# Attention phase: probability-times-value product produced already transposed, with the softmax denominator from a separate ones operand and the PE turn step removed

A Trainium2 kernel in raw Bass, reviewed for correctness before it was run.

## The reference

~~~python
import numpy as np
import jax
import jax.numpy as jnp
def _softmax(x, axis=-1):
    return jax.nn.softmax(x, axis=axis)
def _gelu(x):
    return jax.nn.gelu(x, approximate=True)
def _silu(x):
    return jax.nn.silu(x)
def _sigmoid(x):
    return jax.nn.sigmoid(x)
def _layernorm(x, axis=-1, eps=1e-05):
    m = jnp.mean(x, axis=axis, keepdims=True)
    v = jnp.var(x, axis=axis, keepdims=True)
    return (x - m) / jnp.sqrt(v + eps)
def _scatter_add(tgt, idx, src, axis=0):
    return tgt.at[idx].add(src)
def _segment_sum(src, seg, n):
    return jax.ops.segment_sum(src, seg, n)
kernel_name = 'mk_sandwich_d1_jaxref_r2_dba93c'
def setup_inputs(seed: int=0):
    np.random.seed(seed)
    _w = jnp.asarray
    def _L0_attn_setup():
        import math
        import jax, jax.numpy as jnp
        import numpy as np
        B, S, D, H = (2, 1024, 512, 16)
        HD = D // H
        key = jax.random.key(seed)
        k1, k2, k3 = jax.random.split(key, 3)
        h = jax.random.normal(k1, (B, S, D), dtype=jnp.float32)
        Wqvk = jax.random.normal(k2, (D, 3 * D), dtype=jnp.float32) * (1.0 / math.sqrt(D))
        Wo = jax.random.normal(k3, (D, D), dtype=jnp.float32) * (1.0 / math.sqrt(D))
        return {'h': h, 'Wqvk': Wqvk, 'Wo': Wo}
    _L0_attn_in = _L0_attn_setup()
    def _L0_ffn_setup():
        import jax, jax.numpy as jnp
        import numpy as np
        B, S, D_MODEL, D_FF = (4, 1024, 512, 2048)
        def _quantum_transform(hidden, theta, w_real, w_imag):
            imag = w_imag * jnp.sin(theta + hidden * 0.1)
            quantum_phase = jnp.cos(theta) * w_real + jnp.sin(theta) * w_imag
            return hidden + quantum_phase * imag * 0.1
        key = jax.random.key(seed)
        ks = jax.random.split(key, 8)
        return {'x': jax.random.normal(ks[0], (B, S, D_MODEL), dtype=jnp.float32), 'W1': jax.random.normal(ks[1], (D_MODEL, D_FF), dtype=jnp.float32) * (1.0 / np.sqrt(D_MODEL)), 'b1': jnp.zeros((D_FF,), dtype=jnp.float32), 'quantum_phases': jax.random.normal(ks[2], (D_FF,), dtype=jnp.float32) * (2.0 * np.pi), 'quantum_weights_real': jax.random.normal(ks[3], (D_FF,), dtype=jnp.float32) * 0.1, 'quantum_weights_imag': jax.random.normal(ks[4], (D_FF,), dtype=jnp.float32) * 0.1, 'W2': jax.random.normal(ks[5], (D_FF, D_MODEL), dtype=jnp.float32) * (1.0 / np.sqrt(D_FF)), 'b2': jnp.zeros((D_MODEL,), dtype=jnp.float32)}
    _L0_ffn_in = _L0_ffn_setup()
    _d = {'L0_attn_h': _L0_attn_in['h'], 'L0_attn_Wqvk': _L0_attn_in['Wqvk'], 'L0_attn_Wo': _L0_attn_in['Wo'], 'L0_ffn_W1': _L0_ffn_in['W1'], 'L0_ffn_b1': _L0_ffn_in['b1'], 'L0_ffn_quantum_phases': _L0_ffn_in['quantum_phases'], 'L0_ffn_quantum_weights_real': _L0_ffn_in['quantum_weights_real'], 'L0_ffn_quantum_weights_imag': _L0_ffn_in['quantum_weights_imag'], 'L0_ffn_W2': _L0_ffn_in['W2'], 'L0_ffn_b2': _L0_ffn_in['b2']}
    _x0 = _d['L0_attn_h']
    _d['L0_attn_h'] = jax.random.normal(jax.random.fold_in(jax.random.key(seed), 1), (8, 1024, 512), dtype=_x0.dtype)
    del _x0
    return _d
def reference(L0_attn_h, L0_attn_Wqvk, L0_attn_Wo, L0_ffn_W1, L0_ffn_b1, L0_ffn_quantum_phases, L0_ffn_quantum_weights_real, L0_ffn_quantum_weights_imag, L0_ffn_W2, L0_ffn_b2):
    def _L0_attn_ref(h, Wqvk, Wo):
        import math
        import jax, jax.numpy as jnp
        import numpy as np
        B, S, D, H = (2, 1024, 512, 16)
        HD = D // H
        b, s, d = h.shape
        qvk = (h @ Wqvk).reshape(b, s, 3, H, HD)
        q, v, k = (qvk[:, :, 0], qvk[:, :, 1], qvk[:, :, 2])
        scores = jnp.einsum('bshi,bthi->bsth', q, k)
        mask = jnp.where(jnp.arange(s)[None, :] > jnp.arange(s)[:, None], jnp.float32(-jnp.inf), jnp.float32(0.0))
        scores = scores + mask[None, :, :, None]
        scores = scores / math.sqrt(d)
        weights = jax.nn.softmax(scores, axis=2)
        wv = jnp.einsum('bsth,bthi->bshi', weights, v).reshape(b, s, d)
        return wv @ Wo
    def _L0_ffn_ref(x, W1, b1, quantum_phases, quantum_weights_real, quantum_weights_imag, W2, b2):
        import jax, jax.numpy as jnp
        import numpy as np
        B, S, D_MODEL, D_FF = (4, 1024, 512, 2048)
        def _quantum_transform(hidden, theta, w_real, w_imag):
            imag = w_imag * jnp.sin(theta + hidden * 0.1)
            quantum_phase = jnp.cos(theta) * w_real + jnp.sin(theta) * w_imag
            return hidden + quantum_phase * imag * 0.1
        hidden = jnp.einsum('bsd,df->bsf', x, W1) + b1
        q = _quantum_transform(hidden, quantum_phases, quantum_weights_real, quantum_weights_imag)
        act = jax.nn.relu(q)
        return jnp.einsum('bsf,fd->bsd', act, W2) + b2
    x = L0_attn_h
    x = x + _layernorm(_L0_attn_ref(_layernorm(x, axis=-1), L0_attn_Wqvk, L0_attn_Wo), axis=-1)
    x = x + _layernorm(_L0_ffn_ref(_layernorm(x, axis=-1), L0_ffn_W1, L0_ffn_b1, L0_ffn_quantum_phases, L0_ffn_quantum_weights_real, L0_ffn_quantum_weights_imag, L0_ffn_W2, L0_ffn_b2), axis=-1)
    return x
_drawn_inputs = setup_inputs
def setup_inputs(seed=0):
    import zlib
    import numpy as np
    out = dict(_drawn_inputs(seed))
    spreads = {'L0_ffn_b1': (0.0, 0.1), 'L0_ffn_b2': (0.0, 0.1)}
    factors = {'L0_ffn_quantum_phases': 8.0,
     'L0_ffn_quantum_weights_real': 39.4,
     'L0_ffn_quantum_weights_imag': 8.0}
    for name, (base, spread) in spreads.items():
        noise = np.random.default_rng([zlib.crc32(name.encode()), seed]).standard_normal(out[name].shape)
        drawn = base * np.exp(spread * noise) if base else spread * noise
        out[name] = jnp.asarray(drawn.astype(out[name].dtype))
    for name, factor in factors.items():
        out[name] = (out[name] * factor).astype(out[name].dtype)
    return out
~~~

## The kernel before

This version passed the check below.

Parts that the change does not touch are left out, as marked.

~~~python
import math
from contextlib import ExitStack
import concourse.bass as bass
from concourse import mybir
F32 = mybir.dt.float32
F32R = mybir.dt.float32r
BF16 = mybir.dt.bfloat16
F16 = mybir.dt.float16
I32 = mybir.dt.int32
ALU = mybir.AluOpType
ACT = mybir.ActivationFunctionType
AX_X = mybir.AxisListType.X
P = 128
BATCH, SEQ, D = 8, 1024, 512
HEADS, HD = 16, 32
FF = 2048
CH = 512
TPC = CH // P
KT = D // P
CPB = SEQ // CH
NCH = BATCH * CPB
HPG = P // HD
GROUPS = HEADS // HPG
EPS = 1e-5
VP = 2
VF = HD + 1
VH = VP * VF
VROW = HEADS * VH
START = 1
MASKED = -1e30
PASSES = ((0, 0), (0, 1), (1, 0))
XS, WS, QS = 32.0, 4096.0, 2.0 ** -14
EXPONENT = 0x7F800000
TINY = 2.0 ** -60
def power_of_two_steps(dve, then, amax, top, top_turned, row, top_row, top_spread, spread, pow2, scale):
# ... lines 36 to 42 left out
    then(dve.reciprocal(scale, pow2))
def identity_matrix(pool, tile, sem, before=0):
    pool.memset(tile, 0.0).then_inc(sem, 1)
    pool.wait_ge(sem, before + 1)
    pool.affine_select(out=tile, in_=tile, compare_op=ALU.not_equal, fill=1.0, base=0,
                       pattern=[[-1, P]], channel_multiplier=1).then_inc(sem, 1)
def qkv_phase(nc, x, w_qvk, q_pow2, q_scale, qk_parts, v_parts):
    MM = 12
    QK = 8
    BANKS = 6
    STAGE = 4
    SCHED = [("mm", m) for m in range(6)] + [("tr", 0), ("mm", 6), ("tr", 1), ("mm", 7), ("tr", 2), ("mm", 8),
                                             ("tr", 3), ("mm", 9), ("mm", 10), ("mm", 11)]
    ctx = ExitStack()
    with ctx:
        def sb(name, shape, dt=F32):
            return ctx.enter_context(nc.sbuf_tensor(name, shape, dt))
        def sem(name):
            return ctx.enter_context(nc.semaphore("q_" + name))
# ... lines 62 to 79 left out
        pt = ctx.enter_context(nc.psum_tensor("q_pt", [P, 2, CH], F32))
        pm = ctx.enter_context(nc.psum_tensor("q_pm", [P, BANKS, CH], F32))
# ... lines 82 to 93 left out
        with nc.Block() as block:
            @block.sync
            def _(sp):
                def load(n, e):
                    sp.dma_start(xin[:, e], x_v[n]).then_inc(x_loaded[e], 16)
                def store(i, e):
# ... lines 100 to 105 left out
                    sp.dma_start(v_parts[i].rearrange("(c t p) f -> c p t f", p=P, t=TPC)[e],
                                 vstage[:, :, :, :, :].rearrange("p t h a f -> p t (h a f)")).then_inc(v_stored, 16)
                for s in (*stored, v_stored):
                    sp.sem_inc(s, START)
# ... lines 110 to 124 left out
            def _(pool):
                def rstd_of(n, e):
                    pool.wait_ge(mv_done, n + 1)
                    pool.tensor_tensor(ve[:, e], mv[:, e, :, 1], eps[:, :], ALU.add).then_inc(ve_done, 1)
                    pool.wait_ge(ve_done, n + 1)
                    pool.tensor_tensor(rstd[:, e], ve[:, e], half[:, :], ALU.pow).then_inc(rstd_done, 1)
                pool.memset(half[:, :], -0.5).then_inc(const, 1)
                pool.memset(eps[:, :], EPS).then_inc(const, 1)
                identity_matrix(pool, ident[:, :], const, 2)
                pool.memset(ones[:, :], 1.0).then_inc(const, 1)
                pool.wait_ge(const, 5)
                rstd_of(0, 0)
                pool.memset(vstage[:, :, :, 0, HD:VF], 1.0).then_inc(const, 1)
                pool.memset(vstage[:, :, :, 1:VP, HD:VF], 0.0).then_inc(const, 1)
                with pool.Fori(0, BATCH - 1) as i:
                    for e in range(2):
                        rstd_of(2 * i + e + 1, 1 - e)
                rstd_of(NCH - 1, 1)
            @block.vector
            def _(dve):
                steps = [0]
                def then(ins):
                    steps[0] += 1
                    ins.then_inc(vec_step, 1)
                    dve.wait_ge(vec_step, steps[0])
                def ln_stats(n, e, turn):
                    dve.wait_ge(x_loaded[e], 16 * turn)
                    for t in range(TPC):
                        last = dve.bn_stats(stats[:, e, t, :], xin[:, e, t, :])
# ... lines 154 to 165 left out
                def transposed_lo(n, e, k):
                    dve.wait_ge(tr_hi, KT * n + k + 1)
                    dve.scalar_tensor_tensor(xT[:, e, 1, k, :], pt[:, k % 2, :], XS, xT[:, e, 0, k, :], ALU.mult,
                                             ALU.subtract).then_inc(tr_lo, 1)
                def chunk(i, e, last):
                    n = 2 * i + e
# ... lines 172 to 199 left out
                for k in range(KT):
                    dve.wait_ge(w_hi, k + 1)
                    dve.scalar_tensor_tensor(w[:, 1, k, :], raw[:, k, :], q_scale, w[:, 0, k, :], ALU.mult,
                                             ALU.subtract).then_inc(w_lo, 1)
                    transposed_lo(0, 0, k)
                with dve.Fori(0, BATCH - 1) as i:
# ... lines 206 to 245 left out
            def _(pe):
                def transposes(n, e, k, first=False):
                    if not (first and k < 2):
                        pe.wait_ge(tr_lo, KT * n + k - 1)
# ... lines 250 to 278 left out
                pe.wait_ge(const, 5)
                pe.transpose(pm[0:1, 0, 0:P], top[:, :], ident[:, :]).then_inc(top_turned, 1)
                pe.wait_ge(vec_step, KT + 2)
                pe.matmul(pm[:, 1, 0:2], ones[:, :], top_row[:, :].to_broadcast([1, 2]), start=True, stop=True
                          ).then_inc(top_spread, 1)
                for k in range(2, KT):
                    transposes(0, 0, k, first=True)
                pe.wait_ge(const, 7)
                pe.wait_ge(w_lo, KT)
                with pe.Fori(0, BATCH - 1) as i:
                    for e in range(2):
                        chunk(i, e, False)
                for e in range(2):
                    chunk(BATCH - 1, e, e == 1)
QT = SEQ // P
QC = 256
TQ = QC // P
NC = SEQ // QC
STEPS = [(c, j) for c in range(NC) for j in range(TQ * (c + 1))]
NS = len(STEPS)
LAST_OF_C = [max(k for k, (c, _j) in enumerate(STEPS) if c == cc) for cc in range(NC)]
UNITS = GROUPS
# ... lines 301 to 303 left out
        for half in range(i // TPC + 1):
            n = min((i + 1) * P - half * CH, CH)
            per = CH // n
            out += [(i, half, list(range(h, h + per)), n) for h in range(0, HPG, per)]
    return out
LAG = 6
TURN_AT = [k + LAG + 2 for k in LAST_OF_C]
PIECES = score_pieces()
PIECES_AT = dict(enumerate((3, 3, 3, 2, 2, 2, 1, 2, 2, 3, 2, 2, 2, 2, 2, 3, 2)))
MAX_AT = 17
V_FREE_AT = LAG + 1
Q_FREE_AT = LAST_OF_C[CH // QC - 1] + 1
K_FREE_AT = max(k for k, (_c, j) in enumerate(STEPS) if j < TPC) + 1
WO_AT = list(range(10, 10 + 4 * QT, 4))
WO_AT_LAST = [10, 12, 14, 16, 19, 21, 28, 30]
WO_SMALL, WO_NORM, WO_ADD, WO_STORE = 1, 2, 3, 4
TAIL = WO_AT_LAST[-1] + WO_STORE + 1 - NS
assert sum(PIECES_AT.values()) == len(PIECES)
FIRST_OF_SECOND = next(m for m, (i, _half, _heads, _n) in enumerate(PIECES) if i >= TPC)
class Stage:
    def __init__(self, before, this, after):
        self.before, self.this, self.after = before, this, after
        self.wo_at = (WO_AT if after else WO_AT_LAST, WO_AT if this else WO_AT_LAST)
        self.slots = [(u, k) for u in range(UNITS if this else 1) for k in range(NS if this else TAIL)]
        self.work = self.shared_work()
    def earlier(self, u, k, lag):
        s = u * NS + k - lag
        if s < 0:
# ... lines 332 to 340 left out
    def shared_work(self):
        out = []
        for u, k in self.slots:
            if self.this and (u < UNITS - 1 or self.after):
                n = sum(PIECES_AT.get(kk, 0) for kk in range(k))
                out += [(u, k, "piece", u + 1, m) for m in range(n, n + PIECES_AT.get(k, 0))]
                if k == MAX_AT:
                    out.append((u, k, "max", u + 1, 0))
            for c, at in enumerate(TURN_AT):
                e = self.earlier(u, k, at)
                if e and e[1] == 0:
                    out.append((u, k, "turn", e[0], c))
            out += [(u, k, "wo", b, m) for b, m in self.tiles(u, k, 0)]
        return out
    def at(self, u, k):
        return [(n, what, unit, m) for n, (uu, kk, what, unit, m) in enumerate(self.work) if (uu, kk) == (u, k)]
FIRST, MIDDLE, LAST, DRAIN = Stage(False, True, True), Stage(True, True, True), Stage(True, True, False), \
    Stage(True, False, False)
AHEAD = [("piece", m) for m in range(len(PIECES))] + [("max", 0)]
# ... lines 360 to 366 left out
assert len(MIDDLE.work) % 2 == 0
def wait(engine, sem, count):
    if not (isinstance(count, int) and count <= 0):
        engine.wait_ge(sem, count)
def attention_phase(nc, x, w_o, q_pow2, q_scale, qk_parts, v_parts, x1):
    SCALE = 1.0 / math.sqrt(D)
    KQ = 3 * HD
    KM = KQ + 2
    PR, HR, YR = 5, 10, 4
    LIFT = 8 * math.log(2)
    MS = 2.0 ** 14
    ctx = ExitStack()
    with ctx:
        def sb(name, shape, dt=F32):
            return ctx.enter_context(nc.sbuf_tensor("a_" + name, shape, dt))
        def ps(name, shape):
            return ctx.enter_context(nc.psum_tensor("a_" + name, shape, F32))
        def sem(name):
            return ctx.enter_context(nc.semaphore("a_" + name))
# ... lines 386 to 396 left out
        lift = sb("lift", [P, 1])
        ident = sb("ident", [P, P])
        identb, mask_q, mask_k = (sb(n, [P, P], BF16) for n in ("identb", "mask_q", "mask_k"))
        mx = sb("mx", [P, HPG, QT])
        mx2 = sb("mx2", [P, HPG, QT - TPC])
        nm = sb("nm", [HPG * QT, 2, P], F16)
        osum = sb("osum", [P, TQ, HPG, VF])
        rden = sb("rden", [P, TQ, HPG])
        o = sb("o", [P, 2, TQ, P])
        oT = sb("oT", [P, 2, GROUPS, SEQ], F16)
        stats = sb("stats", [P, YR, 6])
        seen = sb("seen", [P, 1])
        mv = sb("mv", [P, YR, 2])
        small = sb("small", [P, YR, 4])
        half = sb("half", [P, 1])
        eps = sb("eps", [P, 1])
        minus = sb("minus", [P, 1])
        y = sb("y", [P, YR, D])
        xr = sb("xr", [P, 2, D])
        pw = ps("pw", [P, 2, CH])
        pst = ps("pst", [P, 2, HPG, QC])
        acc = ps("acc", [P, TQ, CH])
        w_loaded = [sem(f"w_loaded{n}") for n in range(KT)]
        w_hi, vec_step = sem("w_hi"), sem("vec_step")
        top_turned, top_spread = sem("top_turned"), sem("top_spread")
        const = sem("const")
        qk_loaded = [[sem(f"qk_loaded{b}{c}") for c in range(CPB)] for b in range(2)]
        v_loaded = [sem(f"v_loaded{b}") for b in range(2)]
        work_done, released = sem("work_done"), sem("released")
        max_ready, nm_hi, nm_stored = sem("max_ready"), sem("nm_hi"), sem("nm_stored")
        st_done, exp_done, hi_done = sem("st_done"), sem("exp_done"), sem("hi_done")
        lo_done, pv_done = sem("lo_done"), sem("pv_done")
        acc_read, rden_done, o_done, oT_hi = sem("acc_read"), sem("rden_done"), sem("o_done"), sem("oT_hi")
        stats_done, mv_done, small_done = sem("stats_done"), sem("mv_done"), sem("small_done")
        xr_loaded = [sem(f"xr_loaded{b}") for b in range(2)]
        y_norm, y_done = sem("y_norm"), sem("y_done")
        y_stored = [sem(f"y_stored{b}") for b in range(YR)]
        x_v = x.rearrange("b (t p) d -> b t p d", p=P)
        def load_qk(sp, i, u, c, q):
# ... lines 436 to 441 left out
        def load_v(sp, i, u):
            i, g, b = i + u // UNITS, u % UNITS, u % 2
            sp.dma_start(vt[:, b], v_parts[i].rearrange("(j p) f -> p j f", p=P)
                         [:, :, g * HPG * VH:(g + 1) * HPG * VH]).then_inc(v_loaded[b], 16)
        def load_x(sp, i, t):
            sp.dma_start(xr[:, t % 2, :], x_v[i, t]).then_inc(xr_loaded[t % 2], 16)
        with nc.Block() as wblock:
# ... lines 449 to 462 left out
            def _(pe):
                pe.wait_ge(const, 9)
                pe.wait_ge(vec_step, KT + 1)
                pe.transpose(pw[0:1, 0, 0:P], top[:, :], ident[:, :]).then_inc(top_turned, 1)
                pe.wait_ge(vec_step, KT + 2)
                pe.matmul(pw[:, 1, 0:2], ones[:, :], top_row[:, :].to_broadcast([1, 2]), start=True, stop=True
# ... lines 469 to 494 left out
            def _(act):
                act.wait_ge(vec_step, KT + 6)
                for k in range(KT):
                    act.activation(wo[:, 0, k, :], raw[:, k, :], ACT.Identity, scale=o_scale[:, :]).then_inc(w_hi, 1)
            @wblock.gpsimd
            def _(pool):
                identity_matrix(pool, ident[:, :], const)
                pool.memset(identb[:, :], 0.0).then_inc(const, 1)
                pool.memset(mask_q[:, :], 0.0).then_inc(const, 1)
                pool.memset(mask_k[:, :], 0.0).then_inc(const, 1)
                pool.memset(half[:, :], -0.5)
                pool.memset(eps[:, :], EPS).then_inc(const, 1)
                pool.memset(minus[:, :], -1.0)
                pool.memset(ones[:, :], 1.0)
                pool.memset(lift[:, :], LIFT).then_inc(const, 1)
                for b in range(2):
                    pool.wait_ge(const, 7 + b)
                    pool.memset(kp[b][KQ:KM, :, :], MS).then_inc(const, 1)
                pool.wait_ge(const, 9)
                pool.affine_select(out=identb[:, :], in_=identb[:, :], compare_op=ALU.not_equal, fill=1.0, base=0,
                                   pattern=[[-1, P]], channel_multiplier=1)
# ... lines 516 to 519 left out
        with nc.Block() as block:
            def first_query(k):
                c, j = STEPS[k]
                return P * max(0, j - TQ * c)
# ... lines 524 to 530 left out
            def _(sp):
# ... lines 532 to 536 left out
                def run(i, stage):
                    for u, k in stage.slots:
                        v = UNITS * i + u
                        if k == 0 and stage.this and (u < UNITS - 1 or stage.after) and not (stage is FIRST and u == 0):
                            sp.wait_ge(st_done, NS * v)
                            load_qk(sp, i, u + 1, 1, True)
                            load_qk(sp, i, u + 1, 1, False)
                        if k == V_FREE_AT and stage.this and (u < UNITS - 1 or stage.after) and \
                                not (stage is FIRST and u == 0):
                            sp.wait_ge(pv_done, NS * v)
                            load_v(sp, i, u + 1)
                        if k == Q_FREE_AT and stage.this and (u < UNITS - 2 or stage.after):
                            sp.wait_ge(st_done, NS * v + Q_FREE_AT)
                            load_qk(sp, i, u + 2, 0, True)
                        if k == K_FREE_AT and stage.this and (u < UNITS - 2 or stage.after):
                            sp.wait_ge(st_done, NS * v + K_FREE_AT)
                            load_qk(sp, i, u + 2, 0, False)
                        for b, t in stage.tiles(u, k, WO_STORE):
# ... lines 555 to 560 left out
                        if k == MAX_AT:
                            for at, what, unit, _m in stage.at(u, k):
                                if what == "max":
                                    sp.wait_ge(released, work_before(i, stage) + at + 1)
                                    store_max(unit % 2)
                sp.wait_ge(released, len(AHEAD))
                store_max(0)
                run_all(sp, run)
# ... lines 569 to 571 left out
            def _(pe):
                def piece(b, bank, m):
                    i, half_, heads, n = PIECES[m]
                    diagonal = half_ == i // TPC
# ... lines 576 to 584 left out
                def shared(i, at, before, what, unit, m, stage):
                    bank = ((before if isinstance(before, int) else work_before(0, stage)) + at) % 2
                    wait(pe, released, before + at - 1)
                    if what == "piece":
                        b = unit % 2
                        if m in (0, FIRST_OF_SECOND):
                            pe.wait_ge(qk_loaded[b][int(m > 0)], 96 * (2 * i + unit // 2 + 1))
                        last = piece(b, bank, m)
                    elif what == "max":
                        pe.wait_ge(max_ready, UNITS * i + unit + 1)
                        last = pe.transpose(pw[0:HPG * QT, bank, 0:P], mx[:, :, :].rearrange("p h i -> p (h i)"),
                                            ident[:, :])
                    elif what == "turn":
                        pe.wait_ge(o_done, NC * (UNITS * i + unit) + m + 1)
                        for t in range(TQ):
                            last = pe.transpose(pw[:, bank, t * P:(t + 1) * P], o[:, m % 2, t, :], ident[:, :])
                    else:
                        if m % TQ == 0:
                            turn = next((n for n, it in enumerate(stage.work)
                                         if it[2:] == ("turn", UNITS * unit + UNITS - 1, m // TQ)), 0)
                            pe.wait_ge(released, before + turn + 1)
                        terms = [(g, a, w) for g in range(GROUPS) for w, a in PASSES]
                        for j, (g, a, w) in enumerate(terms):
                            last = pe.matmul(pw[:, bank, :], oT[:, a, g, m * P:(m + 1) * P], wo[:, w, g, :],
                                             start=(j == 0), stop=(j == len(terms) - 1))
                    last.then_inc(work_done, 1)
                def scores(i, u, k, heads):
                    c, j = STEPS[k]
                    b, slot, v, off = u % 2, k % 2, UNITS * i + u, first_query(k)
                    if heads[0] == 0:
                        if k == 0:
                            pe.wait_ge(nm_stored, 32 * v + 32)
                        wait(pe, exp_done, NS * v + k - 1)
                    diagonal = j >= TQ * c
                    for h in heads:
# ... lines 620 to 624 left out
                            last = pe.matmul(pst[:, slot, h, off:off + P], identb[:, :], mask_k[:, :],
                                             start=False, stop=True, skip_group_check=True)
                    if heads[-1] == HPG - 1:
                        last.then_inc(st_done, 1)
                def weigh(i, u, k, t):
                    c, j = STEPS[k]
                    b, v = u % 2, UNITS * i + u
                    first = first_query(k) // P
                    if t < first:
                        return
                    if t == first:
                        pe.wait_ge(lo_done, NS * v + k + 1)
                        if k == 0:
                            pe.wait_ge(v_loaded[b], 16 * (2 * i + u // 2 + 1))
                    if j == 0:
                        wait(pe, acc_read, TQ * (NC * v + c - 1) + t + 1)
                    for h in range(HPG):
                        for part, skip in ((prob_hi, 0), (prob_lo, VF)):
                            last = pe.matmul(acc[:, t, h * VH + skip:(h + 1) * VH],
                                             part[:, k % HR, h, t * P:(t + 1) * P],
                                             vt[:, b, j, h * VH:(h + 1) * VH - skip],
                                             start=(j == 0 and h == 0 and not skip),
                                             stop=(j == TQ * c + t and h == HPG - 1 and skip > 0))
                    if t == TQ - 1:
                        last.then_inc(pv_done, 1)
                PARTS = 2 + TQ
                def run(i, stage):
                    before = work_before(i, stage)
                    for u, k in stage.slots:
# ... lines 654 to 666 left out
            def _(act):
                def exponentials(i, u, k):
                    v, off = UNITS * i + u, first_query(k)
                    wait(act, lo_done, NS * v + k - PR + 1)
                    act.wait_ge(st_done, NS * v + k + 1)
                    act.activation(prob[:, k % PR, :, off:QC], pst[:, k % 2, :, off:QC], ACT.Exp, scale=exp_scale[:, :],
                                   bias=lift[:, :]).then_inc(exp_done, 1)
                def high(i, u, k):
                    v, off = UNITS * i + u, first_query(k)
                    act.wait_ge(exp_done, NS * v + k + 1)
                    wait(act, pv_done, NS * v + k - HR + 1)
                    act.activation(prob_hi[:, k % HR, :, off:QC], prob[:, k % PR, :, off:QC], ACT.Copy
                                   ).then_inc(hi_done, 1)
# ... lines 680 to 694 left out
            def _(dve):
                def maxima(i, at, before, what, unit, m, bank):
                    dve.wait_ge(work_done, before + at + 1)
                    if what == "piece":
                        qt, half_, heads, n = PIECES[m]
                        out = mx2[:, heads[0]:heads[-1] + 1, qt - TPC] if half_ else mx[:, heads[0]:heads[-1] + 1, qt]
                        src = pw[:, bank, 0:n * len(heads)].rearrange("p (h n) -> p h n", n=n)
                        dve.tensor_reduce(out, src, AX_X, ALU.max).then_inc(released, 1)
                        if m == len(PIECES) - 1:
                            dve.wait_ge(released, before + at + 1)
                            dve.tensor_tensor(mx[:, :, TPC:QT], mx[:, :, TPC:QT], mx2[:, :, :], ALU.max
                                              ).then_inc(max_ready, 1)
                    else:
                        v = UNITS * i + unit
                        wait(dve, nm_stored, 32 * v)
                        src = pw[0:HPG * QT, bank, 0:P]
                        dve.tensor_scalar(nm[:, 0, :], src, -1 / MS, None, ALU.mult).then_inc(nm_hi, 1)
                        dve.wait_ge(nm_hi, v + 1)
                        dve.scalar_tensor_tensor(nm[:, 1, :], src, -1 / MS, nm[:, 0, :], ALU.mult,
                                                 ALU.subtract).then_inc(released, 1)
                def sums(i, u, c, t):
                    dve.wait_ge(pv_done, NS * (UNITS * i + u) + STEPS.index((c, TQ * c + t)) + 1)
                    if t == 0:
                        wait(dve, o_done, NC * (UNITS * i + u) + c)
                    dve.tensor_reduce(osum[:, t], acc[:, t, 0:HPG * VH].rearrange("p (h a f) -> p h f a", a=VP, f=VF),
                                      AX_X, ALU.add).then_inc(acc_read, 1)
                def normalise(i, u, c):
                    n = NC * (UNITS * i + u) + c
                    dve.wait_ge(acc_read, TQ * (n + 1))
                    dve.reciprocal(rden[:, :, :], osum[:, :, :, HD]).then_inc(rden_done, 1)
                    dve.wait_ge(rden_done, n + 1)
                    dve.tensor_tensor(o[:, c % 2].rearrange("p t (h f) -> p t h f", f=HD), osum[:, :, :, 0:HD],
                                      rden[:, :, :].unsqueeze(3).to_broadcast([P, TQ, HPG, HD]), ALU.mult
                                      ).then_inc(o_done, 1)
                def turned(i, u, c, at, before, bank):
                    cols = slice(c * QC, (c + 1) * QC)
                    dve.wait_ge(work_done, before + at + 1)
                    dve.tensor_copy(oT[:, 0, u % UNITS, cols], pw[:, bank, 0:QC]).then_inc(oT_hi, 1)
                    dve.wait_ge(oT_hi, NC * (UNITS * i + u) + c + 1)
                    dve.tensor_tensor(oT[:, 1, u % UNITS, cols], pw[:, bank, 0:QC],
                                      oT[:, 0, u % UNITS, cols], ALU.subtract).then_inc(released, 1)
                def wo_stats(i, t, at, before, bank):
                    s, n = t % YR, QT * i + t
                    dve.wait_ge(work_done, before + at + 1)
                    dve.bn_stats(stats[:, s, :], pw[:, bank, :]).then_inc(stats_done, 1)
                    wait(dve, y_stored[s], 16 * (QT // YR * i + t // YR))
                    dve.tensor_copy(y[:, s, :], pw[:, bank, :]).then_inc(released, 1)
                    dve.wait_ge(stats_done, n + 1)
                    dve.tensor_copy(seen[:, :], stats[:, s, 0:1])
                    dve.bn_aggr(mv[:, s, :], stats[:, s, :]).then_inc(mv_done, 1)
                def shared(i, at, before, what, unit, m, stage):
                    bank = ((before if isinstance(before, int) else work_before(0, stage)) + at) % 2
                    if what == "turn":
                        turned(i, unit, m, at, before, bank)
                    elif what == "wo":
                        wo_stats(i + unit, m, at, before, bank)
                    else:
                        maxima(i, at, before, what, unit, m, bank)
                def run(i, stage):
                    before = work_before(i, stage)
                    for u, k in stage.slots:
                        for at, what, unit, m in stage.at(u, k):
                            shared(i, at, before, what, unit, m, stage)
                        e = stage.earlier(u, k, LAG)
                        if e:
                            c, j = STEPS[e[1]]
                            if j >= TQ * c:
                                sums(i, e[0], c, j - TQ * c)
                            if e[1] in LAST_OF_C:
                                normalise(i, e[0], c)
                for at, (what, m) in enumerate(AHEAD):
                    shared(0, at, 0, what, 0, m, None)
                run_all(dve, run)
            @block.gpsimd
            def _(pool):
                def low(i, u, k):
                    v, off = UNITS * i + u, first_query(k)
                    pool.wait_ge(hi_done, NS * v + k + 1)
                    pool.tensor_tensor(prob_lo[:, k % HR, :, off:QC], prob[:, k % PR, :, off:QC],
                                       prob_hi[:, k % HR, :, off:QC], ALU.subtract).then_inc(lo_done, 1)
                def wo_small(i, t):
                    n, s = QT * i + t, t % YR
                    pool.wait_ge(mv_done, n + 1)
                    c = 4 * n
                    pool.tensor_tensor(small[:, s, 0:1], mv[:, s, 1:2], eps[:, :], ALU.add).then_inc(small_done, 1)
                    pool.wait_ge(small_done, c + 1)
                    pool.tensor_tensor(small[:, s, 1:2], small[:, s, 0:1], half[:, :], ALU.pow).then_inc(small_done, 1)
# ... lines 782 to 787 left out
                def wo_add(i, t):
                    n, s = QT * i + t, t % YR
                    pool.wait_ge(y_norm, n + 1)
                    pool.wait_ge(xr_loaded[t % 2], 16 * (QT // 2 * i + t // 2 + 1))
                    pool.tensor_tensor(y[:, s, :], y[:, s, :], xr[:, t % 2, :], ALU.add).then_inc(y_done, 1)
                def run(i, stage):
                    for u, k in stage.slots:
                        e = stage.earlier(u, k, 1)
                        if e:
                            low(i, *e)
                        for b, t in stage.tiles(u, k, WO_SMALL):
                            wo_small(i + b, t)
                        for b, t in stage.tiles(u, k, WO_ADD):
                            wo_add(i + b, t)
                run_all(pool, run)
def ffn_phase(nc, x1, w1, b1, phases, w_real, w_imag, w2, b2, out):
    TWO_PI = 2 * math.pi
    TURN = 6.283185
    PI_IN = 3.1415925
    SLOPE = 0.1
    ROUND = 1.5 * 2 ** 23
# ... lines 809 to 811 left out
    NF = FF // P
    HB = 3
    AR = 2
    ROOM = 1 / 256
    LAG = 2
    TOP = (23, 34)
    SCALED = (28, 39)
    READ_AT, POST_AT = 2, (3, 5)
    STATS_AT, APPLY_AT = 7, 9
    TR_AT = {11: 0, 12: 1, 13: 2, 14: 3}
    ctx = ExitStack()
    with ctx:
        def sb(name, shape, dt=F32):
            return ctx.enter_context(nc.sbuf_tensor("f_" + name, shape, dt))
        def sem(name):
            return ctx.enter_context(nc.semaphore("f_" + name))
# ... lines 828 to 858 left out
        ph = ctx.enter_context(nc.psum_tensor("f_ph", [P, HB, CH], F32))
        pt = ctx.enter_context(nc.psum_tensor("f_pt", [P, CH], F32))
        py = ctx.enter_context(nc.psum_tensor("f_py", [P, TPC, D], F32))
# ... lines 862 to 879 left out
        def freed_at(n, f):
            back = {0: -3, 1: 0, 2: -1, NF - 1: NF - 2}.get(f, f - HB + 1)
            return (max(NF * n + back, 0) if isinstance(n, int) else NF * n + back) + START
        def piece(n, part):
            if n < KT:
                return w1s[:, part, n, :]
            return w2s[:, part, 4 * (n - KT):4 * (n - KT) + 4, :].rearrange("p k d -> p (k d)")
        with nc.Block() as block:
            @block.sync
            def _(sp):
                def load(n, e):
                    sp.dma_start(xin[:, e], x1_v[n]).then_inc(x_loaded[e], 16)
                def finish(n):
                    sp.wait_ge(y_final, n + 1)
                    sp.dma_start(out_v[n], work[:, :, :]).then_inc(y_stored, 16)
                sp.sem_inc(y_stored, START)
                for n, v in enumerate((b1, phases, w_real, w_imag)):
# ... lines 897 to 914 left out
            def _(pool):
                def rstd_of(number, which):
                    pool.wait_ge(mv_done, number + 1)
                    pool.tensor_tensor(ve[:, which], mv[:, which, :, 1], eps[:, which, :], ALU.add).then_inc(ve_done, 1)
                    pool.wait_ge(ve_done, number + 1)
                    pool.tensor_tensor(rstd[:, which], ve[:, which], half[:, :], ALU.pow).then_inc(rstd_done, 1)
# ... lines 921 to 933 left out
            def _(dve):
# ... lines 935 to 953 left out
                def post_read(n):
                    dve.wait_ge(tr_done, KT * min(n + 2, NCH) if isinstance(n, int) else KT * (n + 2))
                    for t in range(TPC):
                        dve.wait_ge(w2_done, TPC * n + t + 1 + START)
                        dve.tensor_tensor(work[:, t, :], py[:, t, :], b2s[:, :], ALU.add).then_inc(y_read, 1)
                def post_stats(n, number):
                    dve.wait_ge(y_read, TPC * n + TPC + START)
                    statistics(number, 0, work)
                def post_residual(n, e, number):
                    scale(number, 0, work, work, y_normed)
                    dve.wait_ge(y_normed, n + 1)
                    dve.tensor_tensor(work[:, :, :], work[:, :, :], xin[:, e], ALU.add).then_inc(y_final, 1)
                def activate_lo(F, s, r):
                    dve.wait_ge(act_hi, F + 1)
                    dve.tensor_tensor(act_r[:, r, 1, :], arg[:, s, :], act_r[:, r, 0, :], ALU.subtract
                                      ).then_inc(act_lo, 1)
                def chunk(i, e, first, last):
                    n = 2 * i + e
                    number = 2 * n
                    for f in range(NF):
                        F = NF * n + f
# ... lines 975 to 988 left out
                        dve.scalar_tensor_tensor(whole[:, s, :], arg[:, s, :], coef[:, f:f + 1], ph[:, bank_of(f), :],
                                                 ALU.mult, ALU.add).then_inc(q_done, 1)
                        if f == POST_AT[0] and not first:
                            post_stats(n - 1, number)
# ... lines 993 to 1016 left out
                def weight_lo(n):
                    dve.wait_ge(w_hi, n + 1)
                    dve.scalar_tensor_tensor(piece(n, 1), raw[:, n, :], scale_w[:, n // KT:n // KT + 1], piece(n, 0),
                                             ALU.mult, ALU.subtract).then_inc(w_lo, 1)
                bias, th, wr, wi = (vec[:, n, :] for n in range(4))
                turns, thr, sin_a, cos_a, over, sin_t, cos_t = (tmp[:, n, :] for n in range(7))
# ... lines 1023 to 1086 left out
            def _(act):
# ... lines 1088 to 1102 left out
                def chunk(i, e, first, last):
                    n = 2 * i + e
                    for f in range(NF):
                        F = NF * n + f
# ... lines 1107 to 1143 left out
            def _(pe):
                def transposes(n, e, k, first=False):
                    if not (first and k == 0):
                        pe.wait_ge(tr_lo, KT * n + k)
# ... lines 1148 to 1161 left out
                def output(n, f):
# ... lines 1163 to 1171 left out
                    if f < NF - 1:
                        last.then_inc(w2_used, 1)
                def chunk(i, e, first, last):
                    n = 2 * i + e
                    for f in range(NF):
# ... lines 1177 to 1210 left out
def layer(nc, x, w_qvk, w_o, w1, b1, phases, w_real, w_imag, w2, b2, out):
    qk_parts = nc.dram_tensor("qk_parts", [BATCH, 2 * GROUPS, 2, P, SEQ], F16, kind="Internal").ap()
    v_parts = nc.dram_tensor("v_parts", [BATCH, SEQ, VROW], F16, kind="Internal").ap()
    x1 = nc.dram_tensor("x1", [BATCH + 2, SEQ, D], F32, kind="Internal").ap()
    with nc.sbuf_tensor("q_pow2", [P, 1], F32) as q_pow2, nc.sbuf_tensor("q_scale", [P, 1], F32) as q_scale:
# ... lines 1216 to 1218 left out
_INS = ["L0_attn_h", "L0_attn_Wqvk", "L0_attn_Wo", "L0_ffn_W1", "L0_ffn_b1", "L0_ffn_quantum_phases",
        "L0_ffn_quantum_weights_real", "L0_ffn_quantum_weights_imag", "L0_ffn_W2", "L0_ffn_b2"]
_OUTS = [((BATCH, SEQ, D), "float32")]
def kernel(**inputs):
# ... lines 1223 to 1228 left out
    for name in _INS:
        a = _np.ascontiguousarray(inputs[name])
        arrays[f"in_{name}_dram"] = a
        args.append(nc.dram_tensor(f"in_{name}_dram", a.shape, _mybir.dt.from_np(a.dtype), kind="ExternalInput").ap())
    for i, (shape, dtype) in enumerate(_OUTS):
        dt = _mybir.dt.from_np(_np.dtype(dtype))
        args.append(nc.dram_tensor(f"out_{i}_dram", shape, dt, kind="ExternalOutput").ap())
# ... lines 1236 to 1240 left out
~~~

## The change

The probability-value product is turned round: V (32 columns of one head) becomes the stationary operand and the probabilities become the moving one. Each head then lands on its own 32 PSUM partitions, already in the layout that the output projection reads. The denominator comes from a constant ones operand in the other half of the same bank, so V loses its extra column and the reciprocal arrives broadcast over the head's partitions. The PE transposes and the DVE sums disappear. DVE normalises and writes the high half of `oT`, Pool writes the low half, and the projection waits on a new semaphore, `oT_lo`.

~~~diff
--- before.py
+++ after.py
@@ -22,9 +22,9 @@
 HPG = P // HD
 GROUPS = HEADS // HPG
 EPS = 1e-5
 VP = 2
-VF = HD + 1
+VF = HD
 VH = VP * VF
 VROW = HEADS * VH
 START = 1
 MASKED = -1e30
@@ -133,10 +133,8 @@
                 identity_matrix(pool, ident[:, :], const, 2)
                 pool.memset(ones[:, :], 1.0).then_inc(const, 1)
                 pool.wait_ge(const, 5)
                 rstd_of(0, 0)
-                pool.memset(vstage[:, :, :, 0, HD:VF], 1.0).then_inc(const, 1)
-                pool.memset(vstage[:, :, :, 1:VP, HD:VF], 0.0).then_inc(const, 1)
                 with pool.Fori(0, BATCH - 1) as i:
                     for e in range(2):
                         rstd_of(2 * i + e + 1, 1 - e)
                 rstd_of(NCH - 1, 1)
@@ -282,9 +280,8 @@
                 pe.matmul(pm[:, 1, 0:2], ones[:, :], top_row[:, :].to_broadcast([1, 2]), start=True, stop=True
                           ).then_inc(top_spread, 1)
                 for k in range(2, KT):
                     transposes(0, 0, k, first=True)
-                pe.wait_ge(const, 7)
                 pe.wait_ge(w_lo, KT)
                 with pe.Fori(0, BATCH - 1) as i:
                     for e in range(2):
                         chunk(i, e, False)
@@ -306,17 +303,16 @@
             per = CH // n
             out += [(i, half, list(range(h, h + per)), n) for h in range(0, HPG, per)]
     return out
 LAG = 6
-TURN_AT = [k + LAG + 2 for k in LAST_OF_C]
 PIECES = score_pieces()
 PIECES_AT = dict(enumerate((3, 3, 3, 2, 2, 2, 1, 2, 2, 3, 2, 2, 2, 2, 2, 3, 2)))
 MAX_AT = 17
 V_FREE_AT = LAG + 1
 Q_FREE_AT = LAST_OF_C[CH // QC - 1] + 1
 K_FREE_AT = max(k for k, (_c, j) in enumerate(STEPS) if j < TPC) + 1
 WO_AT = list(range(10, 10 + 4 * QT, 4))
-WO_AT_LAST = [10, 12, 14, 16, 19, 21, 28, 30]
+WO_AT_LAST = [10, 12, 15, 17, 21, 22, 29, 30]
 WO_SMALL, WO_NORM, WO_ADD, WO_STORE = 1, 2, 3, 4
 TAIL = WO_AT_LAST[-1] + WO_STORE + 1 - NS
 assert sum(PIECES_AT.values()) == len(PIECES)
 FIRST_OF_SECOND = next(m for m, (i, _half, _heads, _n) in enumerate(PIECES) if i >= TPC)
@@ -345,12 +341,8 @@
                 n = sum(PIECES_AT.get(kk, 0) for kk in range(k))
                 out += [(u, k, "piece", u + 1, m) for m in range(n, n + PIECES_AT.get(k, 0))]
                 if k == MAX_AT:
                     out.append((u, k, "max", u + 1, 0))
-            for c, at in enumerate(TURN_AT):
-                e = self.earlier(u, k, at)
-                if e and e[1] == 0:
-                    out.append((u, k, "turn", e[0], c))
             out += [(u, k, "wo", b, m) for b, m in self.tiles(u, k, 0)]
         return out
     def at(self, u, k):
         return [(n, what, unit, m) for n, (uu, kk, what, unit, m) in enumerate(self.work) if (uu, kk) == (u, k)]
@@ -399,11 +391,11 @@
         identb, mask_q, mask_k = (sb(n, [P, P], BF16) for n in ("identb", "mask_q", "mask_k"))
         mx = sb("mx", [P, HPG, QT])
         mx2 = sb("mx2", [P, HPG, QT - TPC])
         nm = sb("nm", [HPG * QT, 2, P], F16)
-        osum = sb("osum", [P, TQ, HPG, VF])
-        rden = sb("rden", [P, TQ, HPG])
-        o = sb("o", [P, 2, TQ, P])
+        rden = sb("rden", [P, 2, QC])
+        o = sb("o", [P, 2, QC])
+        ones_v = sb("ones_v", [P, HD], F16)
         oT = sb("oT", [P, 2, GROUPS, SEQ], F16)
         stats = sb("stats", [P, YR, 6])
         seen = sb("seen", [P, 1])
         mv = sb("mv", [P, YR, 2])
@@ -414,9 +406,9 @@
         y = sb("y", [P, YR, D])
         xr = sb("xr", [P, 2, D])
         pw = ps("pw", [P, 2, CH])
         pst = ps("pst", [P, 2, HPG, QC])
-        acc = ps("acc", [P, TQ, CH])
+        acc = ps("acc", [P, 2, 2, QC])
         w_loaded = [sem(f"w_loaded{n}") for n in range(KT)]
         w_hi, vec_step = sem("w_hi"), sem("vec_step")
         top_turned, top_spread = sem("top_turned"), sem("top_spread")
         const = sem("const")
@@ -425,9 +417,9 @@
         work_done, released = sem("work_done"), sem("released")
         max_ready, nm_hi, nm_stored = sem("max_ready"), sem("nm_hi"), sem("nm_stored")
         st_done, exp_done, hi_done = sem("st_done"), sem("exp_done"), sem("hi_done")
         lo_done, pv_done = sem("lo_done"), sem("pv_done")
-        acc_read, rden_done, o_done, oT_hi = sem("acc_read"), sem("rden_done"), sem("o_done"), sem("oT_hi")
+        acc_read, rden_done, oT_hi, oT_lo = sem("acc_read"), sem("rden_done"), sem("oT_hi"), sem("oT_lo")
         stats_done, mv_done, small_done = sem("stats_done"), sem("mv_done"), sem("small_done")
         xr_loaded = [sem(f"xr_loaded{b}") for b in range(2)]
         y_norm, y_done = sem("y_norm"), sem("y_done")
         y_stored = [sem(f"y_stored{b}") for b in range(YR)]
@@ -505,8 +497,9 @@
                 pool.memset(half[:, :], -0.5)
                 pool.memset(eps[:, :], EPS).then_inc(const, 1)
                 pool.memset(minus[:, :], -1.0)
                 pool.memset(ones[:, :], 1.0)
+                pool.memset(ones_v[:, :], 1.0)
                 pool.memset(lift[:, :], LIFT).then_inc(const, 1)
                 for b in range(2):
                     pool.wait_ge(const, 7 + b)
                     pool.memset(kp[b][KQ:KM, :, :], MS).then_inc(const, 1)
@@ -593,17 +586,11 @@
                     elif what == "max":
                         pe.wait_ge(max_ready, UNITS * i + unit + 1)
                         last = pe.transpose(pw[0:HPG * QT, bank, 0:P], mx[:, :, :].rearrange("p h i -> p (h i)"),
                                             ident[:, :])
-                    elif what == "turn":
-                        pe.wait_ge(o_done, NC * (UNITS * i + unit) + m + 1)
-                        for t in range(TQ):
-                            last = pe.transpose(pw[:, bank, t * P:(t + 1) * P], o[:, m % 2, t, :], ident[:, :])
                     else:
                         if m % TQ == 0:
-                            turn = next((n for n, it in enumerate(stage.work)
-                                         if it[2:] == ("turn", UNITS * unit + UNITS - 1, m // TQ)), 0)
-                            pe.wait_ge(released, before + turn + 1)
+                            pe.wait_ge(oT_lo, NC * (UNITS * (i + unit) + UNITS - 1) + m // TQ + 1)
                         terms = [(g, a, w) for g in range(GROUPS) for w, a in PASSES]
                         for j, (g, a, w) in enumerate(terms):
                             last = pe.matmul(pw[:, bank, :], oT[:, a, g, m * P:(m + 1) * P], wo[:, w, g, :],
                                              start=(j == 0), stop=(j == len(terms) - 1))
@@ -627,25 +614,25 @@
                     if heads[-1] == HPG - 1:
                         last.then_inc(st_done, 1)
                 def weigh(i, u, k, t):
                     c, j = STEPS[k]
-                    b, v = u % 2, UNITS * i + u
-                    first = first_query(k) // P
-                    if t < first:
-                        return
-                    if t == first:
+                    b, v, off = u % 2, UNITS * i + u, first_query(k)
+                    if t == 0:
                         pe.wait_ge(lo_done, NS * v + k + 1)
                         if k == 0:
                             pe.wait_ge(v_loaded[b], 16 * (2 * i + u // 2 + 1))
-                    if j == 0:
-                        wait(pe, acc_read, TQ * (NC * v + c - 1) + t + 1)
-                    for h in range(HPG):
-                        for part, skip in ((prob_hi, 0), (prob_lo, VF)):
-                            last = pe.matmul(acc[:, t, h * VH + skip:(h + 1) * VH],
-                                             part[:, k % HR, h, t * P:(t + 1) * P],
-                                             vt[:, b, j, h * VH:(h + 1) * VH - skip],
-                                             start=(j == 0 and h == 0 and not skip),
-                                             stop=(j == TQ * c + t and h == HPG - 1 and skip > 0))
+                        if j == 0:
+                            wait(pe, acc_read, NC * v + c - 1)
+                    last_j = j == TQ * c + TQ - 1
+                    for part, v_part, place in (((prob_hi, 0, 0), (prob_hi, 1, 0), (prob_hi, None, 1)) if t == 0 else
+                                                ((prob_lo, 0, 0), (prob_lo, None, 1))):
+                        for h in range(HPG):
+                            col = h * VH + HD * (v_part or 0)
+                            lhs = ones_v[:, :] if v_part is None else vt[:, b, j, col:col + HD]
+                            last = pe.matmul(acc[h * HD:(h + 1) * HD, c % 2, place, off:QC], lhs,
+                                             part[:, k % HR, h, off:QC],
+                                             start=(j == 0 and t == 0 and v_part == 0),
+                                             stop=(last_j and t > 0), skip_group_check=True)
                     if t == TQ - 1:
                         last.then_inc(pv_done, 1)
                 PARTS = 2 + TQ
                 def run(i, stage):
@@ -711,29 +698,18 @@
                         dve.tensor_scalar(nm[:, 0, :], src, -1 / MS, None, ALU.mult).then_inc(nm_hi, 1)
                         dve.wait_ge(nm_hi, v + 1)
                         dve.scalar_tensor_tensor(nm[:, 1, :], src, -1 / MS, nm[:, 0, :], ALU.mult,
                                                  ALU.subtract).then_inc(released, 1)
-                def sums(i, u, c, t):
-                    dve.wait_ge(pv_done, NS * (UNITS * i + u) + STEPS.index((c, TQ * c + t)) + 1)
-                    if t == 0:
-                        wait(dve, o_done, NC * (UNITS * i + u) + c)
-                    dve.tensor_reduce(osum[:, t], acc[:, t, 0:HPG * VH].rearrange("p (h a f) -> p h f a", a=VP, f=VF),
-                                      AX_X, ALU.add).then_inc(acc_read, 1)
                 def normalise(i, u, c):
                     n = NC * (UNITS * i + u) + c
-                    dve.wait_ge(acc_read, TQ * (n + 1))
-                    dve.reciprocal(rden[:, :, :], osum[:, :, :, HD]).then_inc(rden_done, 1)
+                    dve.wait_ge(pv_done, NS * (UNITS * i + u) + LAST_OF_C[c] + 1)
+                    dve.reciprocal(rden[:, c % 2, :], acc[:, c % 2, 1, :]).then_inc(rden_done, 1)
+                    wait(dve, oT_lo, n - 1)
                     dve.wait_ge(rden_done, n + 1)
-                    dve.tensor_tensor(o[:, c % 2].rearrange("p t (h f) -> p t h f", f=HD), osum[:, :, :, 0:HD],
-                                      rden[:, :, :].unsqueeze(3).to_broadcast([P, TQ, HPG, HD]), ALU.mult
-                                      ).then_inc(o_done, 1)
-                def turned(i, u, c, at, before, bank):
-                    cols = slice(c * QC, (c + 1) * QC)
-                    dve.wait_ge(work_done, before + at + 1)
-                    dve.tensor_copy(oT[:, 0, u % UNITS, cols], pw[:, bank, 0:QC]).then_inc(oT_hi, 1)
-                    dve.wait_ge(oT_hi, NC * (UNITS * i + u) + c + 1)
-                    dve.tensor_tensor(oT[:, 1, u % UNITS, cols], pw[:, bank, 0:QC],
-                                      oT[:, 0, u % UNITS, cols], ALU.subtract).then_inc(released, 1)
+                    dve.tensor_tensor(o[:, c % 2, :], acc[:, c % 2, 0, :], rden[:, c % 2, :], ALU.mult
+                                      ).then_inc(acc_read, 1)
+                    dve.wait_ge(acc_read, n + 1)
+                    dve.tensor_copy(oT[:, 0, u % UNITS, c * QC:(c + 1) * QC], o[:, c % 2, :]).then_inc(oT_hi, 1)
                 def wo_stats(i, t, at, before, bank):
                     s, n = t % YR, QT * i + t
                     dve.wait_ge(work_done, before + at + 1)
                     dve.bn_stats(stats[:, s, :], pw[:, bank, :]).then_inc(stats_done, 1)
@@ -743,11 +719,9 @@
                     dve.tensor_copy(seen[:, :], stats[:, s, 0:1])
                     dve.bn_aggr(mv[:, s, :], stats[:, s, :]).then_inc(mv_done, 1)
                 def shared(i, at, before, what, unit, m, stage):
                     bank = ((before if isinstance(before, int) else work_before(0, stage)) + at) % 2
-                    if what == "turn":
-                        turned(i, unit, m, at, before, bank)
-                    elif what == "wo":
+                    if what == "wo":
                         wo_stats(i + unit, m, at, before, bank)
                     else:
                         maxima(i, at, before, what, unit, m, bank)
                 def run(i, stage):
@@ -755,14 +729,10 @@
                     for u, k in stage.slots:
                         for at, what, unit, m in stage.at(u, k):
                             shared(i, at, before, what, unit, m, stage)
                         e = stage.earlier(u, k, LAG)
-                        if e:
-                            c, j = STEPS[e[1]]
-                            if j >= TQ * c:
-                                sums(i, e[0], c, j - TQ * c)
-                            if e[1] in LAST_OF_C:
-                                normalise(i, e[0], c)
+                        if e and e[1] in LAST_OF_C:
+                            normalise(i, e[0], STEPS[e[1]][0])
                 for at, (what, m) in enumerate(AHEAD):
                     shared(0, at, 0, what, 0, m, None)
                 run_all(dve, run)
             @block.gpsimd
@@ -771,8 +741,13 @@
                     v, off = UNITS * i + u, first_query(k)
                     pool.wait_ge(hi_done, NS * v + k + 1)
                     pool.tensor_tensor(prob_lo[:, k % HR, :, off:QC], prob[:, k % PR, :, off:QC],
                                        prob_hi[:, k % HR, :, off:QC], ALU.subtract).then_inc(lo_done, 1)
+                def turned_lo(i, u, c):
+                    n, cols = NC * (UNITS * i + u) + c, slice(c * QC, (c + 1) * QC)
+                    pool.wait_ge(oT_hi, n + 1)
+                    pool.tensor_tensor(oT[:, 1, u % UNITS, cols], o[:, c % 2, :], oT[:, 0, u % UNITS, cols],
+                                       ALU.subtract).then_inc(oT_lo, 1)
                 def wo_small(i, t):
                     n, s = QT * i + t, t % YR
                     pool.wait_ge(mv_done, n + 1)
                     c = 4 * n
@@ -794,8 +769,11 @@
                     for u, k in stage.slots:
                         e = stage.earlier(u, k, 1)
                         if e:
                             low(i, *e)
+                        e = stage.earlier(u, k, LAG + 2)
+                        if e and e[1] in LAST_OF_C:
+                            turned_lo(i, e[0], STEPS[e[1]][0])
                         for b, t in stage.tiles(u, k, WO_SMALL):
                             wo_small(i + b, t)
                         for b, t in stage.tiles(u, k, WO_ADD):
                             wo_add(i + b, t)
~~~

## The check

The check is the build for the chip, then a run in the instruction-level simulator with its race detector on. The run must end, and the outputs must be finite and agree with the reference within bounds. The ways it can end:

A. it passes
B. a data race: two accesses to the same memory (SBUF, PSUM or DRAM) that nothing orders, a PSUM bank conflict among them
C. a semaphore race: a wait that different increments can meet, or an increment or clear that is not ordered with a wait and can change what the wait sees
D. deadlock or hang: instructions wait on each other for ever, whether the build finds the cycle, the simulator stops, or the run times out
E. NaN or inf turns up in an output or on the way
F. wrong values: finite, but they differ from the reference by more than the check allows
G. a read of memory that was never written or still holds another tile's data, or an access out of bounds
H. the build refuses the kernel: no space, an operand or instruction that the hardware rules do not allow, or a check of the builder such as low-precision accumulation
I. the chip stops the program with an error

## The review, before the run

**acc, written by PE and read by DVE.** `acc = ps("acc", [P, 2, 2, QC])` is 4 KiB, so `c % 2` selects one whole bank. Total PSUM stays at eight banks: pw 2, pst 4, acc 2.

At `j == 0` the offset is 0. Four `start` matmuls, one per 32-partition quadrant, each clear their own bank × quadrant. They write `place` 0 in full. `v_part` 1 then accumulates, and `place` 1 finds clear bits and overwrites. `None == 0` is false, so `place` 1 never clears its neighbour. This matches the zero-region rule on the Trainium skill's PSUM page.

Later steps with `off = 128` add only to columns 128:256. Both places are fully written before any read.

**acc reuse.** Chunk n = NC·v + c shares its bank with n − 2, since NC = 4 is even. PE waits for `acc_read >= NC*v + c - 1`, which is n − 1, so n − 2 has been normalised. The increment sits on the second DVE reader, after `rden_done` has been waited on, so the reciprocal's read is covered too. DVE starts only after `pv_done` of `LAST_OF_C[c]`. That increment is on the last matmul of t = 1, still one per step.

**o and rden.** DVE overwrites `o[:, c % 2]` after `wait(dve, oT_lo, n - 1)`, so Pool has finished n − 2. The copy waits `acc_read >= n + 1`. `rden` stays on DVE behind `rden_done`.

**oT.** PE waits `oT_lo >= NC*(UNITS*(i+unit)+UNITS-1) + m//TQ + 1`, exactly n + 1 for unit 3 of the right batch. Pool waited on `oT_hi`, so both halves are covered.

Overwriting by the next batch: its unit 0 normalises c = 0..3 at DVE slots 27, 31, 37, 45, counted from the old unit 3. The old tiles reading those columns sit at slots 10/14, 18/22, 26/30, 34/38. DVE waited on `work_done` for each in `wo_stats`. Pool inherits this through `oT_hi`.

**Deadlock.** `LAST_OF_C` is 1, 5, 11, 19. DVE normalises at slots 7, 11, 17, 25 and Pool turns at 9, 13, 19, 27. Even tiles use `oT` at 10, 18, 26, 34, or at 10, 15, 21, 29 in the last batch, always later. Pool slot s needs only DVE slot s − 2 and scores up to s − 1. The tightest `o` reuse is DVE slot 31 against Pool slot 27. In the drain, c = 3 turns at k = 7, tile 6 runs at k = 9, and TAIL stays 15.

**Shared pw queue.** Each remaining item increments `released` once. MIDDLE has 4·39 + 8 = 164 items, so the parity assertion holds.

**const.** The first phase now reaches 5 and the visible PE wait for 7 is removed. In the attention phase `ones_v` carries no increment, but `lift`'s counted memset follows it on Pool, and its readers are in the next Block.

**Layout and values.** Output partition h·32 + f is what the old transpose produced. `VF = HD` gives `VH = 64`, and `col = h*VH + HD*v_part` picks high or low. The products are the same: hi·hi, hi·lo, lo·hi, and both parts times one. Reads cover `off:QC`, exactly what `high` and `low` wrote. The normalising `tensor_tensor` has a single PSUM input. Pool touches only SBUF.

**Space.** About 0.8 KiB more per partition, small beside what the visible buffers use.

**Least trust.** The four column-tile outputs `acc[h * HD:(h + 1) * HD, ...]`, above all the one starting at partition 96, with no explicit tile position. The skill's TensorE page allows column tiles at 0/32/64/96, picked by the output's start partition. `skip_group_check=True` covers the second `stop` in an already closed group. A builder refusal is the main remaining risk.

Chances: A 0.74, B 0.05, C 0.01, D 0.04, E 0.01, F 0.04, G 0.02, H 0.08, I 0.01.

Forecast: A.

## The result

The version passed the check. It also gave the right result on a Trainium2 chip.

## An earlier try

An earlier version of this change deadlocked:

~~~text
DeadlockException: Deadlock detected!
simulate(): machine quiescent with 52 timeline(s) still parked — deadlock:
  core 0 I-11387: parked on DeviceAcquire { device: Engine { engine: PE, component: WAIT_STAGE }, role: OTHER, parts: DeviceParts { mask: 65535, mode: 0 } }
  core 0 I-11387: parked on SemWait { wait: SyncWait { sync_type: semaphore, id: 156, ant_name: Some("a_oT_lo"), wait_mode: sem_ge_imm, wait_value: Some(127), wait_reg: None }, receive_overhead_ns: 29 }
  core 0 I-11388: parked on DeviceAcquire { device: Engine { engine: PE, component: WAIT_STAGE }, role: OTHER, parts: DeviceParts { mask: 65535, mode: 0 } }
  core 0 I-11389: parked on DeviceAcquire { device: Engine { engine: PE, component: WAIT_STAGE }, role: OTHER, parts: DeviceParts { mask: 65535, mode: 0 } }
  core 0 I-11390: parked on DeviceAcquire { device: Engine { engine: PE, component: WAIT_STAGE }, role: OTHER, parts: DeviceParts { mask: 65535, mode: 0 } }
  core 0 I-11391: parked on DeviceAcquire { device: Engine { engine: PE, component: WAIT_STAGE }, role: OTHER, parts: DeviceParts { mask: 65535, mode: 0 } }
[cut]
~~~

From that version to this one:

~~~diff
--- before.py
+++ after.py
@@ -305,19 +305,19 @@
     return out
 LAG = 6
 PIECES = score_pieces()
 PIECES_AT = dict(enumerate((3, 3, 3, 2, 2, 2, 1, 2, 2, 3, 2, 2, 2, 2, 2, 3, 2)))
 MAX_AT = 17
 V_FREE_AT = LAG + 1
 Q_FREE_AT = LAST_OF_C[CH // QC - 1] + 1
 K_FREE_AT = max(k for k, (_c, j) in enumerate(STEPS) if j < TPC) + 1
 WO_AT = list(range(10, 10 + 4 * QT, 4))
-WO_AT_LAST = [10, 12, 14, 16, 19, 21, 28, 30]
+WO_AT_LAST = [10, 12, 15, 17, 21, 22, 29, 30]
 WO_SMALL, WO_NORM, WO_ADD, WO_STORE = 1, 2, 3, 4
 TAIL = WO_AT_LAST[-1] + WO_STORE + 1 - NS
 assert sum(PIECES_AT.values()) == len(PIECES)
 FIRST_OF_SECOND = next(m for m, (i, _half, _heads, _n) in enumerate(PIECES) if i >= TPC)
 class Stage:
     def __init__(self, before, this, after):
         self.before, self.this, self.after = before, this, after
         self.wo_at = (WO_AT if after else WO_AT_LAST, WO_AT if this else WO_AT_LAST)
         self.slots = [(u, k) for u in range(UNITS if this else 1) for k in range(NS if this else TAIL)]
~~~

## Which parts matter

Each of these was run through the same check:

- the change without its part at lines 26 to 286 (from `VF = HD + 1`) of the kernel before: gave wrong values ("output 0 (8, 1024, 512): relative error 7.838e-02 (under 2e-2 is asked for); farthest at (3, 980, 461): -2.356898784637451 for -1.6078823804855347")

## Why

**Schedule of the last batch.** The earlier try decides this place, because only the entries of `WO_AT_LAST` differ between it and this version. Its PE was parked on `a_oT_lo` at 127. The wait is `NC * (UNITS * (i + unit) + UNITS - 1) + m // TQ + 1`. For batch 7 that is 4·31 + m//2 + 1, and the wait is taken only at even m, so 127 means tile 4, which needs chunk c = 2 of the last unit.

`LAST_OF_C` is 1, 5, 11, 19. Pool runs `turned_lo` at `LAG + 2` slots later: 9, 13, 19, 27. In the old list tile 4 stood at slot 19, the slot in which Pool produces its input. Tiles 0, 2 and 6 stood at 10, 14 and 28, each one slot after theirs.

The kernel before used the same list and passed. There the turn was a PE item that DVE then copied into `oT`, and `shared_work` put it before the "wo" item of the same slot. After the change the producer sits on Pool, where `low(i, *e)` comes first in the slot. At Pool slot 19 that is `low` of step 18, and it waits for `hi_done`.

In code order, PE's slot-19 wait stands ahead of the rest of PE's work. The increment it needs stands on Pool behind that `low`. A cycle closes if `hi_done` of step 18 needs PE work that is issued after the wait, for example if ACT runs the next exponentials first. ACT's and PE's slot orders are in lines left out and the dump is cut, so the last link is not shown. The new list puts tiles 0, 2, 4, 6 at 10, 15, 21, 29, and the run ends.

**V layout.** Leaving out the part from `VF = HD + 1`, which also keeps the two `vstage` memsets and the wait for 7, gave wrong values (7.838e-02). With VF = 33 the low half of a head starts at column 33, while the new `weigh` reads `col = h * VH + HD * (v_part or 0)`, which is column 32. The stationary slice would then hold the old column of ones followed by low parts 0 to 30. Feature 0 gains the sum of `prob_hi`, close to 1 after normalising, and the other features get the wrong correction. With `VF = HD` the offset is exact. All reads stay in bounds either way, so only the numbers show the slip.

**Accumulation flags.** `place` 0 and 1 share a bank. `start=(j == 0 and t == 0 and v_part == 0)` is true once per head and chunk, and each head owns one 32-partition quadrant. A second start for the ones operand would clear the quadrant's written bits, so the next add to `place` 0 would overwrite its partial sum. Not run.

**Reuse of acc, o and oT.**
- Chunk n shares its bank with n − 2. PE waits for `acc_read` at `NC * v + c - 1`, which is n − 1 normalised chunks, and the increment is on DVE's second read of the bank. A value one lower would let PE write while n − 2 may still be read. Not run.
- `o` is guarded by `wait(dve, oT_lo, n - 1)`, with the same arithmetic.
- Waiting on `oT_lo` covers both halves of `oT`, since Pool first waited for `oT_hi`.

**Counts.** `oT_lo` and `oT_hi` rise once per chunk, 128 in all, and the highest wait is 128.

**Not settled.** PE in the earlier try had passed tiles 2 and 3 at their old slots; the runs do not show whether the moves of tiles 5 and 6 were needed. They also do not show whether the one-slot margin that remains for tile 0 holds for any reason other than that this schedule ran.

## On a chip

The kernel also gave the right result on a Trainium2 chip, so for that run nothing is left open about its values. The check already looks for PSUM bank conflicts, and the chip run tests the accumulation and bank behaviour on the silicon itself: the Trainium skill's PSUM page says the written bits act per quadrant and column, and that two engines in one bank and quadrant collide. Speed is shown by nothing here.

## The review in hindsight

The forecast was right. The deciding step was the comparison of Pool's turn slots, "9, 13, 19, 27", with the even tiles at "10, 15, 21, 29 in the last batch, always later". That is the margin whose absence at slot 19 deadlocked the earlier try.

One statement was too strong: "Pool slot s needs only DVE slot s − 2 and scores up to s − 1." On that bound, a tie at slot 19 should have been harmless if PE issues slot 18's scores before its slot-19 wait, yet the earlier try hung there. The bound came from `low` and `turned_lo` alone; `wo_small`, one slot after its tile, already needs `mv_done` from DVE slot s − 1. The path through `hi_done` depends on ACT's order, which is left out, so the step should have been marked as open.

The review also did not say why `WO_AT_LAST` had to move. In the kernel before, the tie was resolved by the turn being a PE item placed ahead of "wo".

The layout line `col = h*VH + HD*v_part` was checked with the right numbers, and the run without `VF = HD` confirms that it matters. The place named for least trust, the column tile at partition 96, was accepted by the build and ran correctly.

## What to carry to other kernels

When a producer, or a step that feeds it, moves from the consumer's own engine to another one, look again at every pair that shares a schedule slot: program order no longer resolves the tie, and work ahead of the producer on its new engine can need the waiting engine. Turn the parked semaphore value back into chunk and tile numbers; here 127 names one tile and one slot. When an operand's row layout loses a column, check each hand-written column offset against the new stride, because a slip there can stay in bounds and show only as wrong values.
